# A change to a kernel

A Trainium2 kernel in raw Bass. Each change is traced through the code before it is run; then its result is given, and at the end why.

## The inputs

From the reference program:

~~~python
kernel_name = 'mk_decoder_preln_d1_seqx_r4_6592c0'
~~~

The reference program's inputs, by name, type and shape:

~~~text
x: float32 [32, 100, 256]
ctx_1024: float32 [32, 361, 256]
mask_Bx1x1xS2_if1: int32 [32, 1, 1, 361]
L0_attn_wq: float32 [1024, 256]
L0_attn_wk: float32 [1024, 256]
L0_attn_wv: float32 [1024, 256]
L0_attn_wo: float32 [256, 1024]
L0_xattn_Wq: float32 [256, 256]
L0_xattn_bq: float32 [256]
L0_xattn_Wk: float32 [256, 256]
L0_xattn_bk: float32 [256]
L0_xattn_Wv: float32 [256, 256]
L0_xattn_bv: float32 [256]
L0_xattn_Wo: float32 [256, 256]
L0_xattn_bo: float32 [256]
L0_ffn_centroids: float32 [8, 256]
L0_ffn_w1: float32 [8, 256, 1024]
L0_ffn_b1: float32 [8, 1024]
L0_ffn_w2: float32 [8, 1024, 256]
L0_ffn_b2: float32 [8, 256]
L0_ffn_gamma: float32 [8, 256]
L0_ffn_beta: float32 [8, 256]
~~~

## The kernel

This version passes the check below. Parts that the changes do not touch are left out, as marked.

~~~python
from contextlib import ExitStack
import concourse.bass as bass
from concourse import mybir
F32 = mybir.dt.float32
F32R = mybir.dt.float32r
I32 = mybir.dt.int32
U32 = mybir.dt.uint32
ALU = mybir.AluOpType
ACT = mybir.ActivationFunctionType
AX_X = mybir.AxisListType.X
B, S, D = 32, 100, 256
KD = D // 128
EPS = 1e-5
H1, HD1 = 16, 64
O1 = H1 * HD1
QUAD = 4
QUADS = B // QUAD
QT_TOK = QUAD * S
GH = 4
GB = H1 // GH
GQ = QUAD * GB
ROWS = S * O1 // HD1
NT = O1 // 128
# ... lines 24 to 32 left out
T = 256
# ... lines 34 to 41 left out
def constants(nc, c):
    with nc.semaphore("pool_step") as pool_step, nc.Block() as block:
        @block.gpsimd
        def _(pool):
            pool.memset(c.empty[:, 0:D], 0.0).then_inc(pool_step, 1)
            pool.memset(c.empty[:, D:ROWW], NO_TOKEN).then_inc(pool_step, 1)
            pool.memset(c.ident[:], 0.0).then_inc(pool_step, 1)
# ... lines 49 to 54 left out
            pool.affine_select(out=c.ident[:], in_=c.ident[:], compare_op=ALU.not_equal, fill=1.0, base=0,
                               pattern=[[-1, 128]], channel_multiplier=1).then_inc(pool_step, 1)
            pool.affine_select(out=c.neg_ident[:], in_=c.neg_ident[:], compare_op=ALU.not_equal, fill=-1.0, base=0,
                               pattern=[[-1, 128]], channel_multiplier=1).then_inc(pool_step, 1)
            pool.affine_select(out=c.before[:], in_=c.before[:], compare_op=ALU.is_gt, fill=0.0, base=0,
                               pattern=[[1, S]], channel_multiplier=-1).then_inc(pool_step, 1)
            pool.affine_select(out=c.head_of[:], in_=c.head_of[:], compare_op=ALU.is_ge, fill=0.0, base=0,
                               pattern=[[-HD2, HG]], channel_multiplier=1).then_inc(pool_step, 1)
            pool.wait_ge(pool_step, 12)
            pool.affine_select(out=c.head_of[:], in_=c.head_of[:], compare_op=ALU.is_ge, fill=0.0, base=HD2 - 1,
                               pattern=[[HD2, HG]], channel_multiplier=-1).then_inc(pool_step, 1)
        @block.vector
        def _(dve):
            dve.wait_ge(pool_step, 8)
            dve.tensor_copy(c.ones_r[:], c.ones_f[:])
class Shared:
    pass
def reach(eng, semaphore, value):
    if isinstance(value, int) and value <= 0:
        return
    eng.wait_ge(semaphore, value)
def at_batch(tensor, b, cols):
    if isinstance(b, int):
        return tensor[:, b, cols]
    return tensor[:, bass.ds(b, 1), cols].rearrange("p b d -> p (b d)")
def self_attention(nc, c, x, wqkT, wvT, woT, v_dram, xs):
    with ExitStack() as ctx:
        def sb(name, shape, dt=F32):
            return ctx.enter_context(nc.sbuf_tensor(name, shape, dt))
        def psum(name, shape, dt=F32):
            return ctx.enter_context(nc.psum_tensor(name, shape, dt))
        def sem(name):
            return ctx.enter_context(nc.semaphore(name))
        w_stage = sb("w_stage", [128, 2, KD, O1])
        w_hi = sb("w_hi", [128, 3, KD, O1], F32R)
        w_lo = sb("w_lo", [128, 3, KD, O1], F32R)
        wo_sb = sb("wo_sb", [128, NT, D])
        stats = sb("stats", [S, QUAD, 6])
        mv = sb("mv", [S, QUAD, 2])
        var_eps = sb("var_eps", [S, QUAD])
        rstd = sb("rstd", [S, QUAD])
        xn = sb("xn", [S, QUAD, D])
        x_hi = sb("x_hi", [128, KD, QT_TOK], F32R)
        x_lo = sb("x_lo", [128, KD, QT_TOK], F32R)
        q_t = sb("q_t", [128, 2, ROWS])
        k_t = sb("k_t", [128, 2, ROWS])
        v_tok = sb("v_tok", [S, QUAD, O1])
        v_ext = sb("v_ext", [S, QUAD, H1, HD1 + 1])
# ... lines 103 to 115 stand in the diff
        x_first = sem("x_first")
        x_loaded = sem("x_loaded")
        w_loaded = [sem(f"w_loaded{i}") for i in range(3)]
        w_hi_ready = sem("w_hi_ready")
        w_lo_ready = sem("w_lo_ready")
        wo_loaded = sem("wo_loaded")
        ones_ready = sem("ones_ready")
        stats_ready = sem("stats_ready")
        mv_ready = sem("mv_ready")
        eps_added = sem("eps_added")
        rstd_ready = sem("rstd_ready")
        xn_ready = sem("xn_ready")
        filled = sem("filled")
        drained_act = sem("drained_act")
        drained_dve = sem("drained_dve")
        v_stored = [sem(f"v_stored{i}") for i in range(QUAD)]
        v_loaded = [sem(f"v_loaded{i}") for i in range(QUAD)]
        scores_ready = sem("scores_ready")
        max_ready = sem("max_ready")
        diag_ready = sem("diag_ready")
        shifted_ready = sem("shifted_ready")
        probs_ready = sem("probs_ready")
        pv_ready = sem("pv_ready")
        recip_ready = sem("recip_ready")
        o_ready = sem("o_ready")
        ot_ready = sem("ot_ready")
        ot_copied_act = sem("ot_copied_act")
        ot_copied_dve = sem("ot_copied_dve")
        y_ready = sem("y_ready")
# ... lines 145 to 151 stand in the diff
            for odd in range(2):
                out = dst[64 * odd:64 * odd + 64, :, :].rearrange("p i (s c) -> p i s c", c=H1)[:, :, :, 2 * t + a]
# ... lines 154 to 163 stand in the diff
        block = ctx.enter_context(nc.Block())
        @block.sync
        def _(sp):
            for q in range(QUADS):
                sp.dma_start(c.x[:, QUAD * q:QUAD * (q + 1), 0:D],
                             x[QUAD * q:QUAD * (q + 1)].rearrange("b s d -> s b d")
                             ).then_inc(x_loaded if q else x_first, 16)
            sp.dma_start(wo_sb[:], woT.rearrange("(t p) n -> p t n", p=128)).then_inc(wo_loaded, 16)
            sp.wait_ge(wo_loaded, 16)
            sp.dma_start(xs.rearrange("(k p) d -> p k d", p=128),
                         c.empty[:].unsqueeze(1).to_broadcast([128, SLOTS // 128, ROWW])).then_inc(c.xs_cleared, 16)
            with sp.Fori(0, QUADS) as q:
                for i in range(QUAD):
                    sp.wait_ge(drained_act, q * FILLS + (FX + 2 * i + 2))
                    sp.wait_ge(drained_dve, q * FILLS + (FX + 2 * i + 2))
                    sp.dma_start(v_dram[bass.ds(q * QUAD + i, 1)].rearrange("b s n -> s (b n)"),
                                 v_tok[:, i, :]).then_inc(v_stored[i], 16)
                for i in range(QUAD):
                    sp.wait_ge(v_stored[i], q * 16 + 16)
                    sp.dma_start(v_ext[:, i, :, 0:HD1],
                                 v_dram[bass.ds(q * QUAD + i, 1)].rearrange(
                                     "b s n -> (b s n)").rearrange(
                                     "(h j d) -> j h d", j=S, d=HD1)).then_inc(v_loaded[i], 16)
        @block.scalar
        def _(act):
            for i, (j, w) in enumerate(((2, wvT), (0, wqkT[:, 0:O1]), (1, wqkT[:, O1:2 * O1]))):
                if i >= 2:
                    act.wait_ge(w_lo_ready, i - 1)
                act.dma_start(w_stage[:, i % 2], w.rearrange("(k p) n -> p k n", p=128)).then_inc(w_loaded[i], 16)
                if i == 0:
                    continue
                act.wait_ge(w_loaded[i - 1], 16)
                act.copy(w_hi[:, (i + 1) % 3], w_stage[:, (i - 1) % 2]).then_inc(w_hi_ready, 1)
            act.wait_ge(w_loaded[2], 16)
            act.copy(w_hi[:, 1], w_stage[:, 0]).then_inc(w_hi_ready, 1)
            with act.Fori(0, QUADS) as q:
                for k in range(KD):
                    act.wait_ge(filled, q * FILLS + (k + 1))
                    act.copy(x_hi[:, k], ps_p[k % 2][:, 0:QT_TOK]).then_inc(drained_act, 1)
                for f in range(FX, FV):
                    i, v = (f - FX) // 2, (f - FX) % 2
                    act.wait_ge(filled, q * FILLS + (f + 1))
                    act.copy(v_tok[0:64, i, 512 * v:512 * (v + 1)], ps_p[f % 2][0:64, :]).then_inc(drained_act, 1)
                for f in range(FV, FILLS):
# ... lines 208 to 226 stand in the diff
            pool.memset(v_ext[:, :, :, HD1:HD1 + 1], 1.0).then_inc(ones_ready, 1)
            def inverse_root(q):
                pool.wait_ge(mv_ready, q * QUAD + QUAD)
                pool.sem_inc(pool_passed, 1)
                pool.tensor_scalar(var_eps[:], mv[:, :, 1], EPS, None, ALU.add).then_inc(eps_added, 1)
                pool.wait_ge(eps_added, q + 1)
                pool.tensor_tensor(rstd[:], var_eps[:], c.minus_half[0:S, 0:QUAD], ALU.pow).then_inc(rstd_ready, 1)
            inverse_root(0)
            def quad(q, last):
                for g in range(GQ):
                    pool.wait_ge(max_ready, q * GQ + (g + 1))
                    if g >= 2:
                        pool.wait_ge(shifted_ready, q * GQ + (g - 1))
                    pool.tensor_tensor(diag[:, g % 2],
# ... lines 241 to 247 stand in the diff
            quad(QUADS - 1, True)
        @block.vector
        def _(dve):
            def moments(q):
                for i in range(QUAD):
                    dve.bn_stats(stats[:, i], at_batch(c.x, q * QUAD + i, slice(0, D))).then_inc(stats_ready, 1)
                dve.wait_ge(stats_ready, q * QUAD + QUAD)
                dve.sem_inc(dve_passed, 1)
                for i in range(QUAD):
                    dve.bn_aggr(mv[:, i], stats[:, i]).then_inc(mv_ready, 1)
            def low_bits(i):
                dve.wait_ge(w_hi_ready, i + 1)
                dve.tensor_tensor(w_lo[:, (i + 2) % 3], w_stage[:, i % 2], w_hi[:, (i + 2) % 3].bitcast(F32),
                                  ALU.subtract).then_inc(w_lo_ready, 1)
            dve.wait_ge(x_first, 16)
            moments(0)
            low_bits(0)
            def normalize(q):
                dve.wait_ge(rstd_ready, q + 1)
                for i in range(QUAD):
                    dve.tensor_scalar(xn[:, i], at_batch(c.x, q * QUAD + i, slice(0, D)), mv[:, i, 0:1],
                                      rstd[:, i:i + 1], ALU.subtract, ALU.mult).then_inc(xn_ready, 1)
            normalize(0)
            low_bits(1)
            low_bits(2)
            dve.wait_ge(x_loaded, 16 * (QUADS - 1))
            def quad(q, last):
                for k in range(KD):
                    dve.wait_ge(drained_act, q * FILLS + (k + 1))
                    dve.tensor_tensor(x_lo[:, k], ps_p[k % 2][:, 0:QT_TOK], x_hi[:, k].bitcast(F32),
                                      ALU.subtract).then_inc(drained_dve, 1)
                for f in range(FX, FV):
                    i, v = (f - FX) // 2, (f - FX) % 2
                    dve.wait_ge(filled, q * FILLS + (f + 1))
                    dve.tensor_copy(v_tok[64:S, i, 512 * v:512 * (v + 1)],
                                    ps_p[f % 2][64:S, :]).then_inc(drained_dve, 1)
# ... lines 284 to 322 stand in the diff
            quad(QUADS - 1, True)
        @block.tensor
        def _(pe):
            pe.wait_ge(ones_ready, 1)
            def quad(q):
                pe.wait_ge(xn_ready, q * QUAD + QUAD)
                for k in range(KD):
                    for i in range(QUAD):
                        ins = pe.transpose(ps_p[k % 2][:, S * i:S * (i + 1)], xn[:, i, 128 * k:128 * (k + 1)],
                                           c.ident[0:S, 0:S])
                    ins.then_inc(filled, 1)
                for f in range(FX, FV):
                    i, v = (f - FX) // 2, (f - FX) % 2
                    pe.wait_ge(drained_act, q * FILLS + (f - 1))
                    pe.wait_ge(drained_dve, q * FILLS + (f - 1))
                    if f == FX and isinstance(q, int):
                        pe.wait_ge(w_lo_ready, 1)
                    if f == FX:
                        pe.wait_ge(drained_dve, q * FILLS + KD)
                    for k in range(KD):
                        ins = split3(pe, ps_p[f % 2][0:S, :], x_hi[:, k, S * i:S * (i + 1)],
                                     x_lo[:, k, S * i:S * (i + 1)], w_hi[:, 2, k, 512 * v:512 * (v + 1)],
                                     w_lo[:, 2, k, 512 * v:512 * (v + 1)], k == 0, k == KD - 1)
                    ins.then_inc(filled, 1)
                for f in range(FV, FILLS):
                    t, qk = (f - FV) // 2, (f - FV) % 2
                    if f == FV and isinstance(q, int):
                        pe.wait_ge(w_lo_ready, 3)
                        pe.wait_ge(wo_loaded, 16)
                    pe.wait_ge(drained_act, q * FILLS + (f - 1))
                    pe.wait_ge(drained_dve, q * FILLS + (f - 1))
                    for k in range(KD):
                        ins = split3(pe, ps_p[f % 2][:, 0:QT_TOK], w_hi[:, qk, k, 128 * t:128 * (t + 1)],
                                     w_lo[:, qk, k, 128 * t:128 * (t + 1)], x_hi[:, k], x_lo[:, k],
                                     k == 0, k == KD - 1)
                    ins.then_inc(filled, 1)
# ... lines 359 to 421 stand in the diff
                quad(q)
def paired(eng, emit):
    emit(0, 0, False)
    emit(1, 1, False)
    with eng.Fori(1, B // 2 - 1) as i:
        emit(i * 2, 0, False)
        emit(i * 2 + 1, 1, False)
    emit(B - 2, 0, False)
    emit(B - 1, 1, True)
def row(b):
    return b if isinstance(b, int) else bass.ds(b, 1)
def cross_attention(nc, c, ctx_in, mask, maskT, wq, wk, wv, wo, bq, bk, bv, bo):
    with ExitStack() as ctx:
        def sb(name, shape, dt=F32):
            return ctx.enter_context(nc.sbuf_tensor(name, shape, dt))
        def psum(name, shape, dt=F32):
            return ctx.enter_context(nc.psum_tensor(name, shape, dt))
        def sem(name):
            return ctx.enter_context(nc.semaphore(name))
        KP = KT[0]
        wq_sb = sb("wq2", [128, KD, D])
        wk_st = sb("wk_stage", [128, KD, D])
        wv_st = sb("wv_stage", [128, KD, D])
        wk_hi = sb("wk_hi", [128, KD, D], F32R)
        wk_lo = sb("wk_lo", [128, KD, D], F32R)
        wv_hi = sb("wv_hi", [128, KD, D], F32R)
        wv_lo = sb("wv_lo", [128, KD, D], F32R)
        wo_sb = sb("wo2", [128, KD, D])
        bq_sb = sb("bq", [128, KD])
        bk_sb = sb("bk", [128, KD])
        bv_sb = sb("bv", [KP, D])
        bo_sb = sb("bo", [S, D])
        mask_t = sb("mask_t", [KP, 3, B], I32)
        key_live = sb("key_live", [KP, 3, B])
        key_bias = sb("key_bias", [KP, 3, B])
        mask_i = sb("mask_i", [S, 2, S2], I32)
        mask_f = sb("mask_f", [S, 2, S2])
# ... lines 459 to 474 left out
        v_ext = sb("v_ext2", [KP, 2, 3, H2, 32])
        masked = sb("masked", [S, 2, S2])
        row_max = sb("row_max2", [S, 2, 4])
        diag = sb("diag2", [S, 2, 4, S], F32R)
        probs = sb("probs2", [KP, 2, 3, 4 * S])
        recip = sb("recip2", [S, H2])
        o_raw = sb("o_raw", [128, 4 * S])
        o_norm = sb("o_norm2", [S, D])
        o_t = sb("o_t2", [128, KD * S])
        ps_p = [psum(f"psb_p{i}", [128, 512]) for i in range(2)]
        ps_s = [psum(f"psb_s{i}", [128, 512]) for i in range(2)]
        ps_t = [psum(f"psb_t{i}", [128, 512]) for i in range(2)]
        ps_o = psum("psb_o", [128, 512])
        ps_f = psum("psb_f", [128, 512])
# ... lines 489 to 514 left out
        scores_ready = sem("scores2_ready")
        max_ready = sem("max2_ready")
        diag_ready = sem("diag2_ready")
        shifted_ready = sem("shifted2_ready")
        probs_ready = sem("probs2_ready")
        pv_ready = sem("pv2_ready")
        raw_copied = sem("raw_copied")
        raw_turned = sem("raw_turned")
        recip_ready = sem("recip2_ready")
        o_ready = sem("o2_ready")
        ot_ready = sem("ot2_ready")
        ot_copied = sem("ot2_copied")
        y_ready = sem("y2_ready")
# ... lines 528 to 532 left out
        def bank(pp, f):
            return ps_p[(FILLS * pp + f) % 2]
# ... lines 535 to 542 left out
        def _(sp):
            for dst, src in ((wk_st, wk), (wv_st, wv), (wq_sb, wq), (wo_sb, wo)):
                sp.dma_start(dst[:], src.rearrange("(k p) n -> p k n", p=128)).then_inc(w_loaded, 16)
            sp.dma_start(bq_sb[:], bq).then_inc(w_loaded, 16)
            sp.dma_start(bk_sb[:], bk).then_inc(w_loaded, 16)
            sp.dma_start(bv_sb[:], bv.rearrange("(o n) -> o n", o=1).to_broadcast([KP, D])).then_inc(w_loaded, 16)
            sp.dma_start(bo_sb[:], bo.rearrange("(o n) -> o n", o=1).to_broadcast([S, D])).then_inc(w_loaded, 16)
# ... lines 550 to 552 left out
            def load(pb, p, _):
# ... lines 554 to 564 left out
                sp.dma_start(mask_i[:, p, :], m.to_broadcast([S, S2])).then_inc(mask_loaded[p], 16)
            paired(sp, load)
        @block.gpsimd
        def _(pool):
# ... lines 569 to 571 left out
            pool.memset(v_ext[:, :, :, :, HD2:32], 0.0).then_inc(pad_ready, 1)
# ... lines 573 to 579 left out
            def ln_step(pb):
                pool.wait_ge(mv_ready, pb + 1)
                pool.sem_inc(pool_passed, 1)
                pool.tensor_scalar(var_eps[:], mv[:, 1:2], EPS, None, ALU.add).then_inc(eps_added, 1)
                pool.wait_ge(eps_added, pb + 1)
                pool.tensor_tensor(rstd[:], var_eps[:], c.minus_half[0:S, 0:1], ALU.pow).then_inc(rstd_ready, 1)
            def mask_step(pb, pp):
# ... lines 587 to 591 left out
                pool.tensor_copy(v_ext[:, pp, :, :, HD2:HD2 + 1].rearrange("p k h o -> p k (h o)"),
                                 live.to_broadcast([KP, 3, H2])).then_inc(ones_ready, 1)
            def bo_step(pb):
                pool.wait_ge(xn_ready, pb + 1)
                xb = at_batch(c.x, pb, slice(0, D))
                pool.tensor_tensor(xb, xb, bo_sb[:], ALU.add).then_inc(bo_added, 1)
            def place(pb, pp, g):
                pool.wait_ge(q_split, 2 * pb + 2)
                for src, dst in ((q_hi, qd_hi), (q_lo, qd_lo)):
                    pool.tensor_tensor(dst[:, pp, g], src[:, S * g:S * (g + 1)].unsqueeze(1).to_broadcast([128, HG, S]),
                                       c.head_of[:].unsqueeze(2).to_broadcast([128, HG, S]),
                                       ALU.mult).then_inc(qd_ready, 1)
            def diagonal(b, u):
                pool.wait_ge(max_ready, b * H2 + 4 * (u + 1))
                reach(pool, shifted_ready, b * 12 + 3 * (u - 1))
                pool.tensor_tensor(diag[:, u % 2], c.neg_ident[0:S, 0:S].unsqueeze(1).to_broadcast([S, 4, S]),
                                   row_max[:, u % 2].unsqueeze(2).to_broadcast([S, 4, S]),
# ... lines 609 to 631 left out
        def _(act):
# ... lines 633 to 655 left out
            def exps(b, u, kt):
                if kt == 0:
                    reach(act, pv_ready, b * 4 + (u - 1))
                i = 3 * u + kt
                act.wait_ge(shifted_ready, b * 12 + (i + 1))
                act.sem_inc(act_passed, 1)
                bias = key_bias[0:KT[kt], kt, b:b + 1] if isinstance(b, int) else key_bias[0:KT[kt], kt, bass.ds(b, 1)]
                act.activation(probs[0:KT[kt], u % 2, kt], ps_t[i % 2][0:KT[kt], 0:4 * S], ACT.Exp,
                               bias=bias, scale=HD2 ** -0.5).then_inc(probs_ready, 1)
            def raw_out(b):
                act.wait_ge(pv_ready, b * 4 + 4)
                act.copy(o_raw[:], ps_o[:, 0:4 * S]).then_inc(raw_copied, 1)
            def turned_out(b):
                act.wait_ge(ot_ready, b + 1)
                act.copy(o_t[:], ps_f[:, 0:KD * S]).then_inc(ot_copied, 1)
# ... lines 671 to 701 left out
        def _(dve):
            for j, (hi, lo, st) in enumerate(((wk_hi, wk_lo, wk_st), (wv_hi, wv_lo, wv_st))):
                dve.wait_ge(w_hi_ready, j + 1)
                dve.tensor_tensor(lo[:], st[:], hi[:].bitcast(F32), ALU.subtract).then_inc(w_lo_ready, 1)
            def norm_stats(pb):
                dve.bn_stats(stats[:], at_batch(c.x, pb, slice(0, D))).then_inc(stats_ready, 1)
# ... lines 708 to 710 left out
            def normalize(pb):
                dve.wait_ge(rstd_ready, pb + 1)
                dve.tensor_scalar(xn[:], at_batch(c.x, pb, slice(0, D)), mv[:, 0:1], rstd[:], ALU.subtract,
# ... lines 714 to 725 left out
            def keys(pb, pp):
                for g in range(KD):
                    dve.wait_ge(drained_act, pb * NA + ACT_OF[K0 + g])
                    dve.scalar_tensor_tensor(out=k_lo[:, pp, g], in0=bank(pp, K0 + g)[:, 0:S2E],
                                             scalar=bk_sb[:, g:g + 1], in1=k_hi[:, pp, g].bitcast(F32),
                                             op0=ALU.add, op1=ALU.subtract).then_inc(drained_dve, 1)
            def values(pb, pp):
                for kt in range(3):
                    dve.wait_ge(filled, pb * FILLS + (V0 + kt + 1))
                    n = KT[kt]
                    dve.tensor_tensor(v_ext[0:n, pp, kt, :, 0:HD2],
                                      bank(pp, V0 + kt)[0:n, 0:D].rearrange("p (h d) -> p h d", h=H2),
                                      bv_sb[0:n, :].rearrange("p (h d) -> p h d", h=H2),
                                      ALU.add).then_inc(drained_dve, 1)
            def maximum(b, p, h):
# ... lines 741 to 744 left out
                dve.wait_ge(scores_ready, b * H2 + (h + 1))
                dve.sem_inc(dve_passed, 1)
                dve.tensor_tensor_reduce(masked[:, h % 2], ps_s[h % 2][0:S, 0:S2], mask_f[:, p], 1.0, -3.0e38,
                                         ALU.add, ALU.max,
                                         row_max[:, (h // 4) % 2, h % 4:h % 4 + 1]).then_inc(max_ready, 1)
# ... lines 750 to 752 left out
            def quotients(b):
                o = ps_f[0:S, 0:H2 * 32].rearrange("p (h d) -> p h d", h=H2)
                dve.wait_ge(raw_turned, b + 1)
                dve.reciprocal(recip[:], o[:, :, HD2]).then_inc(recip_ready, 1)
                dve.wait_ge(recip_ready, b + 1)
                dve.tensor_tensor(o_norm[:].rearrange("p (h d) -> p h d", h=H2), o[:, :, 0:HD2],
                                  recip[:].unsqueeze(2).to_broadcast([S, H2, HD2]), ALU.mult).then_inc(o_ready, 1)
            def residual(b):
                dve.wait_ge(y_ready, b + 1)
                dve.wait_ge(bo_added, b + 1)
                xb = at_batch(c.x, b, slice(0, D))
                dve.tensor_tensor(xb, ps_f[0:S, 0:D], xb, ALU.add).then_inc(x2_ready, 1)
# ... lines 765 to 799 left out
        def _(pe):
# ... lines 801 to 804 left out
            def context(pb, pp):
                reach(pe, ctx_loaded[pp], (pb - pp) * 16 + 32)
                for k in range(KD):
                    bank_free(pe, pb, C0 + k)
                    for kt in range(3):
                        ins = pe.transpose(bank(pp, k)[:, KT0[kt]:KT0[kt] + KT[kt]],
                                           c_tok[0:KT[kt], pp, kt, 128 * k:128 * (k + 1)],
                                           c.ident[0:KT[kt], 0:KT[kt]])
                    ins.then_inc(filled, 1)
            def turn_x(pb, pp):
                bank_free(pe, pb, XT)
                pe.wait_ge(xn_ready, pb + 1)
                for k in range(KD):
                    ins = pe.transpose(bank(pp, XT)[:, S * k:S * (k + 1)], xn[:, 128 * k:128 * (k + 1)],
                                       c.ident[0:S, 0:S])
# ... lines 820 to 828 left out
            def keys(pb, pp):
                pe.wait_ge(drained_dve, pb * ND + DVE_OF[1])
                for g in range(KD):
                    bank_free(pe, pb, K0 + g)
                    for k in range(KD):
                        cols = slice(128 * g, 128 * (g + 1))
# ... lines 835 to 837 left out
            def values(pb, pp):
                for kt in range(3):
                    bank_free(pe, pb, V0 + kt)
                    rows = slice(KT0[kt], KT0[kt] + KT[kt])
# ... lines 842 to 845 left out
            def scores(b, p, h):
# ... lines 847 to 850 left out
                reach(pe, max_ready, b * H2 + (h - 1))
                pe.matmul(ps_s[h % 2][0:S, 0:S2E], qd_hi[:, p, h // HG, h % HG, :], k_hi[:, p, h // HG],
                          start=True, stop=True).then_inc(scores_ready, 1)
            def shifted(b, p, u, kt):
                if u == 0 and kt == 0:
                    pe.wait_ge(drained_dve, b * ND + DVE_OF[K0 + 1])
                g, heads = u // 2, slice(4 * (u % 2), 4 * (u % 2) + 4)
                i, n = 3 * u + kt, KT[kt]
                reach(pe, probs_ready, b * 12 + (i - 1))
                rows = slice(KT0[kt], KT0[kt] + n)
                out = ps_t[i % 2][0:n, 0:4 * S]
                split3(pe, out, k_hi[:, p, g, rows], k_lo[:, p, g, rows],
                       qd_hi[:, p, g, heads].rearrange("p h s -> p (h s)"),
                       qd_lo[:, p, g, heads].rearrange("p h s -> p (h s)"), True, False)
                if kt == 0:
                    pe.wait_ge(diag_ready, b * 4 + (u + 1))
                pe.matmul(out, c.ones_r[0:S, 0:n], diag[:, u % 2].rearrange("p h s -> p (h s)"),
                          start=False, stop=True).then_inc(shifted_ready, 1)
            def weighted(b, p, u):
# ... lines 870 to 873 left out
                for kt in range(3):
                    pe.wait_ge(probs_ready, b * 12 + (3 * u + kt + 1))
                    n = KT[kt]
                    for h in range(4):
                        ins = pe.matmul(ps_o[32 * h:32 * (h + 1), S * u:S * (u + 1)], v_ext[0:n, p, kt, 4 * u + h, :],
                                        probs[0:n, u % 2, kt, S * h:S * (h + 1)], start=(kt == 0), stop=(kt == 2))
                ins.then_inc(pv_ready, 1)
            def turn_raw(b):
                pe.wait_ge(raw_copied, b + 1)
                reach(pe, x2_ready, b)
                for u in range(4):
                    ins = pe.transpose(ps_f[0:S, 128 * u:128 * (u + 1)], o_raw[:, S * u:S * (u + 1)], c.ident[:])
                ins.then_inc(raw_turned, 1)
            def turn_out(b):
                pe.wait_ge(o_ready, b + 1)
                for k in range(KD):
                    ins = pe.transpose(ps_f[:, S * k:S * (k + 1)], o_norm[:, 128 * k:128 * (k + 1)],
                                       c.ident[0:S, 0:S])
                ins.then_inc(ot_ready, 1)
            def project(b):
                pe.wait_ge(ot_copied, b + 1)
                for k in range(KD):
                    ins = pe.matmul(ps_f[0:S, 0:D], o_t[:, S * k:S * (k + 1)], wo_sb[:, k, :],
                                    start=(k == 0), stop=(k == KD - 1))
                ins.then_inc(y_ready, 1)
# ... lines 899 to 960 left out
def route(nc, c, centT, xs):
    with ExitStack() as ctx:
        def sb(name, shape, dt=F32):
            return ctx.enter_context(nc.sbuf_tensor(name, shape, dt))
        def psum(name, shape, dt=F32):
            return ctx.enter_context(nc.psum_tensor(name, shape, dt))
# ... lines 967 to 995 left out
        ps_x = [psum(f"psc_x{i}", [128, 512]) for i in range(4)]
        ps_a = [psum(f"psc_a{i}", [128, 512]) for i in range(2)]
        ps_b = psum("psc_b", [128, 512])
        ps_n = psum("psc_n", [128, 512])
# ... lines 1000 to 1020 left out
        def _(pool):
            pool.iota(c.x[:, :, D:ROWW].rearrange("s b o -> s (b o)"), pattern=[[S, B]], base=0, channel_multiplier=1,
                      allow_small_or_imprecise_dtypes=True).then_inc(tables_ready, 1)
            pool.iota(first_w[:], pattern=[[-1, E]], base=E, channel_multiplier=0,
# ... lines 1025 to 1027 left out
            pool.iota(steps[:], pattern=[[T, MAXT]], base=0, channel_multiplier=0,
                      allow_small_or_imprecise_dtypes=True).then_inc(tables_ready, 1)
            pool.iota(tile_no[:], pattern=[[1, TILES + 1]], base=0, channel_multiplier=0,
                      allow_small_or_imprecise_dtypes=True).then_inc(tables_ready, 1)
            pool.wait_ge(mv_ready, B)
            pool.tensor_scalar(var_eps[:], mv[:, :, 1], EPS, None, ALU.add).then_inc(eps_added, 1)
# ... lines 1034 to 1052 left out
        def _(pe):
            def turn(q):
# ... lines 1055 to 1057 left out
                for k in range(KD):
                    for i in range(QUAD):
                        ins = pe.transpose(ps_x[2 * (q % 2) + k][:, S * i:S * (i + 1)],
                                           feats[:, q % 2, i, 128 * k:128 * (k + 1)], c.ident[0:S, 0:S])
# ... lines 1062 to 1082 left out
        def _(dve):
# ... lines 1084 to 1109 left out
            def over_e(t):
                return t.unsqueeze(2).to_broadcast([S, B, E])
            def over_b(t):
                return t.unsqueeze(1).to_broadcast([S, B, E])
# ... lines 1114 to 1118 left out
            link(dve.tensor_tensor(best[:], best[:], over_b(nan_w[:]), ALU.add))
# ... lines 1120 to 1123 left out
            src, step, k = totals, 1, 0
            while step < B:
                dst = scan[k % 2]
                dve.tensor_copy(dst[:, 0:step], src[:, 0:step])
                link(dve.tensor_tensor(dst[:, step:B], src[:, step:B], src[:, 0:B - step], ALU.add))
                src, step, k = dst, 2 * step, k + 1
            link(dve.tensor_tensor(more[:], src[:, B - 1].unsqueeze(2).to_broadcast([S, E, MAXT]),
                                   steps[:].unsqueeze(1).to_broadcast([S, E, MAXT]), ALU.is_gt))
            link(dve.tensor_reduce(n_tiles[:], more[:], AX_X, ALU.add))
            end, step, j = n_tiles, 1, 0
            while step < E:
                dst = ends[j % 2]
                dve.tensor_copy(dst[:, 0:step], end[:, 0:step])
                link(dve.tensor_tensor(dst[:, step:E], end[:, step:E], end[:, 0:E - step], ALU.add))
# ... lines 1138 to 1140 left out
            link(dve.tensor_tensor(pos[:], src[:], totals[:], ALU.subtract))
            link(dve.tensor_tensor(pos[:], ps_b[0:S, 0:B * E].rearrange("p (b e) -> p b e", e=E), pos[:], ALU.add))
            link(dve.tensor_tensor(pos[:], pos[:], over_b(start[:]), ALU.add))
            link(dve.tensor_tensor(pos[:], pos[:], onehot[:], ALU.mult))
            link(dve.tensor_reduce(slot_f[:], pos[:], AX_X, ALU.add))
            dve.tensor_copy(slot[:], slot_f[:]).then_inc(slot_ready, 1)
            link(dve.tensor_tensor(past[:], end[0:1].unsqueeze(1).to_broadcast([1, TILES + 1, E]),
                                   tile_no[:].unsqueeze(2).to_broadcast([1, TILES + 1, E]), ALU.is_le))
            link(dve.tensor_reduce(expert_f[:], past[:], AX_X, ALU.add))
            link(dve.tensor_scalar(expert_f[:], expert_f[:], float(E - 1), None, ALU.min))
            dve.tensor_copy(c.tile_expert[:], expert_f[:])
def experts(nc, c, xs, w1, w2, gamma, beta, b1, b2, centroids, out):
    with ExitStack() as ctx:
        def sb(name, shape, dt=F32):
            return ctx.enter_context(nc.sbuf_tensor(name, shape, dt))
        def psum(name, shape, dt=F32):
            return ctx.enter_context(nc.psum_tensor(name, shape, dt))
# ... lines 1158 to 1184 left out
        ps_x = psum("psd_x", [128, KD * T])
        ps_h = [psum(f"psd_h{i}", [128, 512]) for i in range(4)]
        ps_y = [psum(f"psd_y{i}", [128, 512]) for i in range(NH)]
# ... lines 1188 to 1211 left out
        y_ready = sem("y4_ready")
# ... lines 1213 to 1227 left out
        def _(sp):
            def load_rows(j, p):
                reach(sp, xf_ready, j - 1)
                reach(sp, token_ready, j - 1)
                src = xs[j * T:(j + 1) * T, :] if isinstance(j, int) else xs[bass.ds(j * T, T), :]
                sp.dma_start(rows[:, p], src.rearrange("(t r) d -> r t d", r=128)).then_inc(rows_loaded[p], 16)
# ... lines 1234 to 1237 left out
            sp.dma_start(cen[:], centroids.rearrange("(o e) d -> o e d", o=1).to_broadcast([128, E, D])
                         ).then_inc(tables, 16)
            sp.dma_start(b2_sb[:], b2.rearrange("(o e) d -> o e d", o=1).to_broadcast([128, E, D])
# ... lines 1241 to 1252 left out
        def _(pool):
            def inverse_root(n):
                pool.wait_ge(mv_ready, n * NH + NH)
                pool.sem_inc(pool_passed, 1)
                pool.tensor_scalar(var_eps[:], mv[:, :, 1], EPS, None, ALU.add).then_inc(eps_added, 1)
                pool.wait_ge(eps_added, n + 1)
                pool.tensor_tensor(rstd[:], var_eps[:], c.minus_half[:, 0:NH], ALU.pow).then_inc(rstd_ready, 1)
            def prepare(j, p):
# ... lines 1261 to 1263 left out
                pool.tensor_tensor(xf[:, p], rows[:, p, :, 0:D], feats[:], ALU.add).then_inc(xf_ready, 1)
# ... lines 1265 to 1308 left out
        def _(dve):
            dve.wait_ge(tables, 16 * 5)
            def moments(n, src):
                for t in range(NH):
                    dve.bn_stats(stats[:, t], src[:, t, 0:D]).then_inc(stats_ready, 1)
# ... lines 1314 to 1317 left out
            def normalize(n, dst, src, ready):
                dve.wait_ge(rstd_ready, n + 1)
                for t in range(NH):
                    ins = dve.tensor_scalar(dst[:, t], src[:, t, 0:D], mv[:, t, 0:1], rstd[:, t:t + 1], ALU.subtract,
# ... lines 1322 to 1335 left out
            def weigh(j, p):
                e = expert_of(dve, j)
                reach(dve, ez_ready, j)
                dve.tensor_tensor(prod[:], feats[:], cen[:, bass.ds(e, 1), :].to_broadcast([128, NH, D]),
                                  ALU.mult).then_inc(prod_ready, 1)
                dve.wait_ge(prod_ready, j + 1)
                dve.tensor_reduce(z[:], prod[:], AX_X, ALU.add).then_inc(z_ready, 1)
# ... lines 1343 to 1347 left out
                dve.tensor_scalar(ez[:], ez[:], 1.0, None, ALU.add).then_inc(alpha_step, 1)
                dve.wait_ge(alpha_step, 2 * j + 1)
                dve.reciprocal(alpha[:, p], ez[:]).then_inc(alpha_step, 1)
# ... lines 1351 to 1354 left out
            def step(j, p, last):
# ... lines 1356 to 1358 left out
                for f in range(1, NF, 2):
# ... lines 1360 to 1362 left out
                    dve.tensor_scalar(hid[:, f], ps_h[f % 4][:, 0:T], b1_sb[:, f, bass.ds(e, 1)], 0.0, ALU.add,
# ... lines 1364 to 1374 left out
                for t in range(NH):
                    dve.wait_ge(y_filled, NH * j + (t + 1))
                    dve.tensor_tensor(y[:, t], ps_y[t][:, 0:D], b2_sb[:, bass.ds(e, 1), :].rearrange(
                        "p o d -> p (o d)"), ALU.add).then_inc(y_ready, 1)
                for t in range(NH):
                    dve.wait_ge(y_ready, NH * j + (t + 1))
                    dve.scalar_tensor_tensor(out=res[:, p, t], in0=y[:, t], scalar=alpha[:, p, t:t + 1],
                                             in1=xf[:, p, t], op0=ALU.mult, op1=ALU.add).then_inc(res_ready, 1)
            over_tiles(dve, step)
        @block.tensor
        def _(pe):
            def turn(j, p):
                pe.wait_ge(xhat_ready, j + 1)
                reach(pe, h_in_ready, j)
                for k in range(KD):
                    for t in range(NH):
                        ins = pe.transpose(ps_x[:, T * k + 128 * t:T * k + 128 * (t + 1)],
                                           xhat[:, t, 128 * k:128 * (k + 1)], c.ident[:])
                ins.then_inc(turned, 1)
            turn(0, 0)
            def step(j, p, last):
# ... lines 1396 to 1407 left out
                reach(pe, y_ready, NH * j)
# ... lines 1409 to 1414 left out
def build(nc, ins, out):
    c = Shared()
    with ExitStack() as ctx:
        def sb(name, shape, dt=F32):
            return ctx.enter_context(nc.sbuf_tensor(name, shape, dt))
        c.x = sb("x_all", [S, B, ROWW])
        c.ident = sb("ident", [128, 128])
        c.neg_ident = sb("neg_ident", [128, 128])
        c.ones_f = sb("ones_f", [128, 128])
        c.ones_r = sb("ones_r", [128, 128], F32R)
        c.before = sb("before", [S, S])
# ... lines 1426 to 1428 left out
        xs = nc.dram_tensor("routed_rows", (SLOTS, ROWW), F32, kind="Internal").ap()
# ... lines 1430 to 1471 left out
    arrays, ins = {}, {}
# ... lines 1473 to 1475 left out
        ins[name] = nc.dram_tensor(f"in_{name}", v.shape, _mybir.dt.from_np(v.dtype), kind="ExternalInput").ap()
# ... lines 1477 to 1480 left out
~~~

## The check

Each version is built for the chip and then run in the instruction-level simulator with its race detector on. The run must end, and the outputs must be finite and agree with the reference within bounds. A version can fail by a data race, a semaphore race, a deadlock, NaN or inf, wrong values, a read of memory that it has not written, or a refusal by the build. The simulator fills memory that was never written with NaN and refuses most reads of bytes that still belong to an earlier tile.

## Change 1, to the kernel above

~~~diff
--- before.py
+++ after.py
@@ -103,13 +103,13 @@
         row_max = sb("row_max", [S, 2, GH])
         diag = sb("diag", [S, 2, GH, S], F32R)
         probs = sb("probs", [S, 2, GH * S])
-        recip = sb("recip", [S, GH])
+        recip = sb("recip", [S, 2, GH])
         o_norm = sb("o_norm", [S, 2, GH * HD1])
         o_t = sb("o_t", [128, 2, ROWS // 2])
         ps_p = [psum(f"ps_p{i}", [128, 512]) for i in range(2)]
         ps_s = [psum(f"ps_s{i}", [128, 512]) for i in range(2)]
         ps_t = [psum(f"ps_t{i}", [128, 512]) for i in range(2)]
-        ps_o = psum("ps_o", [128, 512])
+        ps_o = [psum("ps_o", [128, 512]), ps_p[1]]
         ps_ot = psum("ps_ot", [128, 512])
         dve_passed = sem("dve_passed_a")
         pool_passed = sem("pool_passed_a")
@@ -145,7 +145,16 @@
         x1_ready = sem("x1_ready")
         FX, FV = KD, KD + 2 * QUAD
         FILLS = FV + 2 * NT
-        TAIL = 4
+        ROUNDS = GQ // 2
+        TAIL = 3
+        def batch_of(g):
+            return 2 * (g // (2 * GB)) + g % 2
+        def quarter_of(g):
+            return g % (2 * GB) // 2
+        def in_round(r):
+            return (2 * r, 2 * r + 1) if 0 <= r < ROUNDS else ()
+        def last_round_of_pair(r):
+            return 0 <= r < ROUNDS and r % GB == GB - 1
         def spread(copy, f, a):
             t, dst = (f - FV) // 2, (q_t if (f - FV) % 2 == 0 else k_t)
             src = ps_p[f % 2][64 * a:64 * a + 64, 0:QT_TOK].rearrange("p (i s) -> p i s", s=S)
@@ -154,10 +163,10 @@
                 ins = copy(out, src[:, odd::2, :])
             return ins
         def copy_ot(copy, g, a):
-            src = ps_ot[64 * a:64 * a + 64, 0:2 * S].rearrange("p (w k two) -> p w k two", w=2, two=2)
+            src = ps_ot[64 * a:64 * a + 64, 2 * S * (g % 2):2 * S * (g % 2 + 1)].rearrange("p (w k two) -> p w k two", w=2, two=2)
             for odd in range(2):
-                base = (g % GB) * GH * S // 2
-                out = o_t[64 * odd:64 * odd + 64, (g // GB) % 2, base:base + GH * S // 2].rearrange(
+                base = quarter_of(g) * GH * S // 2
+                out = o_t[64 * odd:64 * odd + 64, g % 2, base:base + GH * S // 2].rearrange(
                     "p (w a k) -> p w a k", w=2, a=2)[:, :, a, :]
                 ins = copy(out, src[:, :, :, odd])
             return ins
@@ -208,19 +217,17 @@
                     act.wait_ge(filled, q * FILLS + (f + 1))
                     ins = spread(act.copy, f, 0)
                     ins.then_inc(drained_act, 1)
-                for j in range(GQ + TAIL):
-                    if 0 <= j - 1 < GQ:
-                        g = j - 1
+                for r in range(ROUNDS + TAIL):
+                    for g in in_round(r - 1):
                         act.wait_ge(shifted_ready, q * GQ + (g + 1))
                         if g >= 2:
                             act.wait_ge(pv_ready, q * GQ + (g - 1))
                         act.activation(probs[:, g % 2], ps_t[g % 2][0:S, 0:GH * S], ACT.Exp,
                                        scale=HD1 ** -0.5).then_inc(probs_ready, 1)
-                    if 0 <= j - 3 < GQ:
-                        g = j - 3
+                    for g in in_round(r - 2):
                         act.wait_ge(ot_ready, q * GQ + (g + 1))
-                        if g >= 2 * GB and g % GB == 0:
-                            act.wait_ge(y_ready, q * QUAD + (g // GB - 1))
+                        if g == 2 * GB:
+                            act.wait_ge(y_ready, q * QUAD + 2)
                         copy_ot(act.copy, g, 0).then_inc(ot_copied_act, 1)
         @block.gpsimd
         def _(pool):
@@ -241,7 +248,7 @@
                                        c.neg_ident[0:S, 0:S].unsqueeze(1).to_broadcast([S, GH, S]),
                                        row_max[:, g % 2].unsqueeze(2).to_broadcast([S, GH, S]),
                                        ALU.mult).then_inc(diag_ready, 1)
-                    if g == 6 and not last:
+                    if g == 7 and not last:
                         inverse_root(q + 1)
             with pool.Fori(0, QUADS - 1) as q:
                 quad(q, False)
@@ -284,39 +291,38 @@
                 for f in range(FV, FILLS):
                     dve.wait_ge(filled, q * FILLS + (f + 1))
                     spread(dve.tensor_copy, f, 1).then_inc(drained_dve, 1)
-                for j in range(GQ + TAIL):
-                    if j < GQ:
-                        g = j
+                for r in range(ROUNDS + TAIL):
+                    for g in in_round(r):
                         dve.wait_ge(scores_ready, q * GQ + (g + 1))
                         if g >= 2:
                             dve.wait_ge(diag_ready, q * GQ + (g - 1))
                         dve.reduce_max(row_max[:, g % 2], ps_s[g % 2][0:S, 0:GH * S].rearrange(
                             "p (h j) -> p h j", h=GH), AX_X).then_inc(max_ready, 1)
-                    if 0 <= j - 2 < GQ:
-                        g = j - 2
+                    for g in in_round(r - 2):
                         dve.wait_ge(pv_ready, q * GQ + (g + 1))
-                        o = ps_o[0:S, 0:GH * (HD1 + 1)].rearrange("p (h d) -> p h d", h=GH)
-                        dve.reciprocal(recip[:], o[:, :, HD1]).then_inc(recip_ready, 1)
+                        o = ps_o[g % 2][0:S, 0:GH * (HD1 + 1)].rearrange("p (h d) -> p h d", h=GH)
+                        dve.reciprocal(recip[:, g % 2], o[:, :, HD1]).then_inc(recip_ready, 1)
                         dve.wait_ge(recip_ready, q * GQ + (g + 1))
                         if g >= 2:
                             dve.wait_ge(ot_ready, q * GQ + (g - 1))
                         dve.tensor_tensor(o_norm[:, g % 2].rearrange("p (h d) -> p h d", h=GH), o[:, :, 0:HD1],
-                                          recip[:].unsqueeze(2).to_broadcast([S, GH, HD1]),
+                                          recip[:, g % 2].unsqueeze(2).to_broadcast([S, GH, HD1]),
                                           ALU.mult).then_inc(o_ready, 1)
-                    if 0 <= j - 3 < GQ:
-                        g = j - 3
+                    for g in in_round(r - 3):
+                        if last_round_of_pair(r - 3):
+                            i = batch_of(g)
+                            dve.wait_ge(y_ready, q * QUAD + (i + 1))
+                            xb = at_batch(c.x, q * QUAD + i, slice(0, D))
+                            dve.tensor_tensor(xb, ps_p[0][0:S, D * (i % 2):D * (i % 2 + 1)], xb,
+                                              ALU.add).then_inc(x1_ready, 1)
+                    for g in in_round(r - 2):
                         dve.wait_ge(ot_ready, q * GQ + (g + 1))
-                        if g >= 2 * GB and g % GB == 0:
-                            dve.wait_ge(y_ready, q * QUAD + (g // GB - 1))
+                        if g == 2 * GB:
+                            dve.wait_ge(y_ready, q * QUAD + 2)
                         copy_ot(dve.tensor_copy, g, 1).then_inc(ot_copied_dve, 1)
-                    if 0 <= j - 4 < GQ and (j - 4) % GB == GB - 1:
-                        i = (j - 4) // GB
-                        dve.wait_ge(y_ready, q * QUAD + (i + 1))
-                        xb = at_batch(c.x, q * QUAD + i, slice(0, D))
-                        dve.tensor_tensor(xb, ps_p[i % 2][0:S, 0:D], xb, ALU.add).then_inc(x1_ready, 1)
-                    if j == 6 and not last:
+                    if r == 3 and not last:
                         moments(q + 1)
-                    if j == 9 and not last:
+                    if r == 5 and not last:
                         normalize(q + 1)
             with dve.Fori(0, QUADS - 1) as q:
                 quad(q, False)
@@ -359,63 +365,64 @@
                 pe.wait_ge(drained_act, q * FILLS + FILLS)
                 pe.wait_ge(drained_dve, q * FILLS + FILLS)
                 def head(src, g, h):
-                    i, lo = g // GB, 64 * ((g // GB) % 2)
-                    r = ((g % GB) * GH + h) * S
+                    i = batch_of(g)
+                    lo, r = 64 * (i % 2), (quarter_of(g) * GH + h) * S
                     return src[lo:lo + 64, i // 2, r:r + S]
-                for j in range(GQ + TAIL):
-                    if j < GQ:
-                        g = j
-                        if g >= 2:
-                            pe.wait_ge(max_ready, q * GQ + (g - 1))
-                        for h in range(GH):
+                for r in range(ROUNDS + TAIL):
+                    pair = in_round(r)
+                    if pair and r >= 1:
+                        pe.wait_ge(max_ready, q * GQ + 2 * r)
+                    for h in range(GH):
+                        for g in pair:
                             ins = pe.matmul(ps_s[g % 2][0:S, S * h:S * (h + 1)], head(q_t, g, h), head(k_t, g, h),
                                             start=True, stop=True)
-                        ins.then_inc(scores_ready, 1)
-                    if 0 <= j - 1 < GQ:
-                        g = j - 1
+                            if h == GH - 1:
+                                ins.then_inc(scores_ready, 1)
+                    for g in in_round(r - 2):
+                        i = batch_of(g)
+                        if quarter_of(g) == 0:
+                            pe.wait_ge(v_loaded[i], q * 16 + 16)
+                        pe.wait_ge(probs_ready, q * GQ + (g + 1))
                         if g >= 2:
-                            pe.wait_ge(probs_ready, q * GQ + (g - 1))
+                            pe.wait_ge(o_ready, q * GQ + (g - 1))
                         for h in range(GH):
+                            ins = pe.matmul(ps_o[g % 2][0:S, (HD1 + 1) * h:(HD1 + 1) * (h + 1)],
+                                            probs[:, g % 2, S * h:S * (h + 1)],
+                                            v_ext[:, i, quarter_of(g) * GH + h, :], start=True, stop=True)
+                        ins.then_inc(pv_ready, 1)
+                    pair = in_round(r - 1)
+                    if pair and r >= 2:
+                        pe.wait_ge(probs_ready, q * GQ + 2 * (r - 1))
+                    for h in range(GH):
+                        for g in pair:
                             pe.matmul(ps_t[g % 2][0:S, S * h:S * (h + 1)], head(k_t, g, h), head(q_t, g, h),
                                       start=(h == 0), stop=False, skip_group_check=True)
+                    for g in pair:
                         pe.wait_ge(diag_ready, q * GQ + (g + 1))
-                        ins = pe.matmul(ps_t[g % 2][0:S, 0:GH * S], c.ones_r[0:S, 0:S],
-                                        diag[:, g % 2].rearrange("p h j -> p (h j)"), start=False, stop=True,
-                                        skip_group_check=True)
-                        ins.then_inc(shifted_ready, 1)
-                    if 0 <= j - 2 < GQ:
-                        g = j - 2
-                        if g % GB == 0:
-                            pe.wait_ge(v_loaded[g // GB], q * 16 + 16)
-                        pe.wait_ge(probs_ready, q * GQ + (g + 1))
-                        if g >= 1:
-                            pe.wait_ge(o_ready, q * GQ + g)
-                        for h in range(GH):
-                            ins = pe.matmul(ps_o[0:S, (HD1 + 1) * h:(HD1 + 1) * (h + 1)],
-                                            probs[:, g % 2, S * h:S * (h + 1)],
-                                            v_ext[:, g // GB, (g % GB) * GH + h, :], start=True, stop=True)
-                        ins.then_inc(pv_ready, 1)
-                    if 0 <= j - 3 < GQ:
-                        g = j - 3
+                        pe.matmul(ps_t[g % 2][0:S, 0:GH * S], c.ones_r[0:S, 0:S],
+                                  diag[:, g % 2].rearrange("p h j -> p (h j)"), start=False, stop=True,
+                                  skip_group_check=True).then_inc(shifted_ready, 1)
+                    for g in in_round(r - 3):
+                        if last_round_of_pair(r - 3):
+                            i = batch_of(g)
+                            pe.wait_ge(ot_copied_act, q * GQ + (2 * (r - 3) + 2))
+                            pe.wait_ge(ot_copied_dve, q * GQ + (2 * (r - 3) + 2))
+                            if i >= 2:
+                                pe.wait_ge(x1_ready, q * QUAD + (i - 1))
+                            heads = o_t[:, i % 2, :].rearrange("p (s t) -> p t s", t=NT)
+                            for t in range(NT):
+                                ins = pe.matmul(ps_p[0][0:S, D * (i % 2):D * (i % 2 + 1)], heads[:, t, :],
+                                                wo_sb[:, t, :], start=(t == 0), stop=(t == NT - 1))
+                            ins.then_inc(y_ready, 1)
+                    for g in in_round(r - 2):
                         pe.wait_ge(o_ready, q * GQ + (g + 1))
-                        if g >= 1:
-                            pe.wait_ge(ot_copied_act, q * GQ + g)
-                            pe.wait_ge(ot_copied_dve, q * GQ + g)
+                        if g >= 2:
+                            pe.wait_ge(ot_copied_act, q * GQ + (g - 1))
+                            pe.wait_ge(ot_copied_dve, q * GQ + (g - 1))
                         for w in range(2):
-                            ins = pe.transpose(ps_ot[:, S * w:S * (w + 1)], o_norm[:, g % 2, 128 * w:128 * (w + 1)],
-                                               c.ident[0:S, 0:S])
+                            ins = pe.transpose(ps_ot[:, 2 * S * (g % 2) + S * w:2 * S * (g % 2) + S * (w + 1)],
+                                               o_norm[:, g % 2, 128 * w:128 * (w + 1)], c.ident[0:S, 0:S])
                         ins.then_inc(ot_ready, 1)
-                    if 0 <= j - 4 < GQ and (j - 4) % GB == GB - 1:
-                        i = (j - 4) // GB
-                        pe.wait_ge(ot_copied_act, q * GQ + (j - 3))
-                        pe.wait_ge(ot_copied_dve, q * GQ + (j - 3))
-                        if i >= 2:
-                            pe.wait_ge(x1_ready, q * QUAD + (i - 1))
-                        heads = o_t[:, i % 2, :].rearrange("p (s t) -> p t s", t=NT)
-                        for t in range(NT):
-                            ins = pe.matmul(ps_p[i % 2][0:S, 0:D], heads[:, t, :], wo_sb[:, t, :],
-                                            start=(t == 0), stop=(t == NT - 1))
-                        ins.then_inc(y_ready, 1)
                 pe.wait_ge(x1_ready, q * QUAD + QUAD)
             quad(0)
             with pe.Fori(1, QUADS) as q:
~~~

### Trace

1. Hunks in order.
- `recip` becomes [S, 2, GH].
- `ps_o` becomes `[psum("ps_o"), ps_p[1]]`: odd groups write PV into the `ps_p[1]` bank.
- New `ROUNDS` = 8, `TAIL` = 3, and helpers `batch_of`, `quarter_of`, `in_round`, `last_round_of_pair`.
- `copy_ot` reads `ps_ot` columns 200·(g%2) to 200·(g%2+1), and writes `o_t` slot g%2 at base `quarter_of(g)`·200.
- ACT loop runs by rounds: exp for round r-1, `copy_ot` for round r-2; the `y_ready` wait is only at g = 8.
- Pool: `inverse_root(q+1)` moves to g = 7.
- DVE loop runs by rounds: max, reciprocal and `o_norm`, residual from `ps_p[0]` columns D·(i%2), `copy_ot`; `moments` at r = 3, `normalize` at r = 5.
- PE loop runs by rounds: interleaved scores, PV into `ps_o[g%2]`, shifted, projection into `ps_p[0]` halves, transposes into `ps_ot` halves.

2. Indices. GH = 4, GB = 4, GQ = 16. `batch_of`: g = 0..7 gives 0,1,0,1,…; g = 8..15 gives 2,3,2,3,…. `quarter_of`: g = 0,1 → 0; g = 6,7 → 3; g = 8,9 → 0. Each (batch, quarter) pair occurs once, and `batch_of(g) % 2 == g % 2`, so the `o_t` slot g%2 matches `o_t[:, i % 2]`. `last_round_of_pair` holds for rounds 3 and 7, so the projection runs at r = 6 and r = 10; `range(11)` includes 10. PSUM tensors are still 8, `ps_o` needs 260 columns of 512, and `ps_ot` needs 400 of 512. All in bounds.

3. Row tiles in scores. `head` uses `lo = 64 * (i % 2)`, so consecutive matmuls alternate between row tile 0 and row tile 64. Could two row tiles write one bank? g even writes `ps_s[0]` from rows 0–63 and g odd writes `ps_s[1]` from rows 64–127. The same split holds for `ps_t`. The full-row `ones_r` matmul into `ps_t[g%2]` follows `pe.wait_ge(diag_ready…)`, as in the old code order. Each head matmul of the pair targets its own bank.

4. `ps_s` reuse. PE at round r waits `max_ready >= q*16 + 2r`, which covers both maxima of round r-1 (g = 2r-2, 2r-1). `scores_ready` counts g = 2r at h = 3, then g = 2r+1. DVE reads `ps_s[0]` while PE may still write `ps_s[1]`, a different bank. `ps_t`: `probs_ready >= 2(r-1)` covers both exps of round r-2. `probs` reuse: ACT waits `pv_ready >= g-1`, which is PV of g-2. These close.

5. `ps_o[1]` = `ps_p[1]`. The first write, PV g = 1 at r = 2, comes after `drained_act` and `drained_dve >= q*FILLS + FILLS`. Later PV writes wait `o_ready >= g-1`, the `o_norm` read of g-2 in the same bank. The next quad's transposes into `ps_p[1]` follow `x1_ready >= q*4+4`. That is incremented on DVE at r = 10, after g = 15's `o_norm`. PE also waited `o_ready >= 16` before the g = 15 transpose. The projection has left `ps_p[1]`, so nothing else uses it.

6. Projection and residual in `ps_p[0]`, r = 6, g = 6, 7, i = 0, 1. PE writes columns 0:256 (8 matmuls, `y_ready` → 1), then for i = 1 columns 256:512. The waits before i = 1 are `ot_copied_act` and `ot_copied_dve >= 8`, already met for i = 0. `if i >= 2` is false, so there is no `x1_ready` wait. DVE: `dve.wait_ge(y_ready, q * QUAD + (i + 1))` = 1, then it reads `ps_p[0][0:S, 0:256]`. `ps_p[0]` is [128, 512] fp32, one 2 KiB bank. Does anything hold the i = 1 matmuls until that read ends, or hold the read until they end? No printed line does. DVE at r = 6 first waits `pv_ready` for g = 8, 9 and `ot_ready >= 7, 8`, all issued on PE before the projection. So the read on partitions 0–99 is unordered with PE writes to the same bank and quadrants. The Trainium skill, "PSUM — Partial Sum Buffer", states that two engines on one bank × quadrant collide even at disjoint columns, and that guards go by bank, not by address. This is a bank conflict. The data itself would be right, because `start=True` clears bits and not data.

7. The same place at r = 10. For i = 2 the wait is `x1_ready >= 1`, the read of half 0, while the i = 1 read of half 1 is not named there. PE has meanwhile waited on later DVE counts such as `o_ready`, so that one is ordered. For i = 3 the wait is `x1_ready >= 2`, so the i = 2 read (`y_ready >= 3`) is again unordered with the i = 3 matmuls.

8. `ps_ot` halves, r = 2. PE waits `o_ready >= 1`, transposes g = 0 into columns 0:200 (`ot_ready` → 1), waits `o_ready >= 2`, and transposes g = 1 into 200:400. ACT waits `ot_ready >= 1` and reads partitions 0–63, columns 0:200. DVE does both `o_norm` ops, waits `ot_ready >= 1`, and reads partitions 64–127, columns 0:200. The g = 1 transpose writes all 128 partitions of the same bank. For g = 1 there is no `ot_copied` wait, since `g >= 2` is false. So the g = 0 copies and the g = 1 transpose are unordered in one bank. In general, transpose g waits `ot_copied >= g-1`, which is the copy of g-2 only; the copy of g-1 in the other half stays free to overlap. The old `ot_copied >= g` wait that covered the whole bank is gone. This conflict occurs at r = 2 of quad 0, earlier than step 6.

9. Deadlock check. PE r: scores need max of r-1 (DVE r-1). PV of round r-2 needs exp (ACT r-1), which needs shifted (PE r-1). Shifted needs diag, which needs max of r-1 and shifted of g-2. Transposes need `o_ready` from DVE r, which needs PV of PE r and `ot_ready` of g-2 (PE r-1). At r = 6: the PE projection needs `ot_copied >= 8` from r = 5, and the g = 8 copy waits `y_ready >= 2` from PE r = 6, which is issued before the transposes. The DVE residual precedes `copy_ot`. Pool after g = 7 waits `mv_ready` from DVE r = 3, which follows the max of g = 7. `normalize` at r = 5 needs `rstd_ready`, which Pool gives before diag 8. No cycle.

10. Other checks. `o_t` slot 1 at g = 9 follows the g = 8 wait `y_ready >= 2` in each engine's stream, so both projections are done. `recip[:, g%2]` is rewritten after `ot_ready >= g-1` of an earlier step and `pv_ready`. PV g waited `o_ready >= g-1`, so the read of g-2 is complete. `v_loaded[i]` is waited at quarter 0 for each of the four batches. `xn` is rewritten at r = 5, long after the `filled` counts.

11. Weighing. Byte-level ordering holds everywhere traced, the values would be right, and no hang appears. Two new unordered accesses share a PSUM bank: PE's `ps_ot` transposes against the ACT and DVE copies (step 8, met first), and the projection against the residual in `ps_p[0]` (steps 6 and 7). No semaphore orders them on any schedule. Whether the detector works per bank or per byte is not shown, and the Trainium skill does not say. The check counts a bank conflict as a data race, so the forecast is a race at `ps_ot` in the first quad.

Verdict before the run: it fails with a data race (chance of passing: 14 in 100).

### Result

The version failed with a data race.

~~~text
PsumBankConflict: PSUM bank conflict (core 0): DVE READ(ps_ot) and the earlier PE WRITE(ps_ot) both use PSUM bank 7, partitions 64-95, and nothing orders them: the earlier instruction is PE instruction #208 and engine DVE is only synchronized with PE instructions through #206.
Prior Instruction I-1578 :  PE Matmult out=[dt.float32@ps_ot_set+300:[[512, 128], [1, 100]]] in=[dt.float32@ident_set:[[128, 100], [1, 100]], dt.float32@o_norm_set+384:[[512, 100], [1, 128]]] start_tensor_calc=True stop_tensor_calc=True is_transpose=True tile_size=(128, 128) tile_position=(0, 0)  update:S[ot_ready]++1
Current Instruction I-786 : DVE TensorCopy wait:S[ot_ready]>=R[DVE_tmp_749] out=[dt.float32@o_t_set+50:[[1600, 64], [100, 2], [1, 50]]] in=[dt.float32@ps_ot_set+32768:[[512, 64], [2, 100]]] 
~~~

## Trying a fix

Step 8 found it: PE write #208 is the odd group's transpose (`ps_ot` columns 300-399), the DVE read the even group's copy (columns 0-199, partitions 64-127), ordered only through #206. Steps 6 and 7 name the same slip in `ps_p[0]`, mended here too.

~~~diff
--- before.py
+++ after.py
@@ -226,5 +226,5 @@
                                        scale=HD1 ** -0.5).then_inc(probs_ready, 1)
                     for g in in_round(r - 2):
-                        act.wait_ge(ot_ready, q * GQ + (g + 1))
+                        act.wait_ge(ot_ready, q * GQ + (g - g % 2 + 2))
                         if g == 2 * GB:
                             act.wait_ge(y_ready, q * QUAD + 2)
@@ -312,10 +312,10 @@
                         if last_round_of_pair(r - 3):
                             i = batch_of(g)
-                            dve.wait_ge(y_ready, q * QUAD + (i + 1))
+                            dve.wait_ge(y_ready, q * QUAD + (i - i % 2 + 2))
                             xb = at_batch(c.x, q * QUAD + i, slice(0, D))
                             dve.tensor_tensor(xb, ps_p[0][0:S, D * (i % 2):D * (i % 2 + 1)], xb,
                                               ALU.add).then_inc(x1_ready, 1)
                     for g in in_round(r - 2):
-                        dve.wait_ge(ot_ready, q * GQ + (g + 1))
+                        dve.wait_ge(ot_ready, q * GQ + (g - g % 2 + 2))
                         if g == 2 * GB:
                             dve.wait_ge(y_ready, q * QUAD + 2)
@@ -418,6 +418,6 @@
                         pe.wait_ge(o_ready, q * GQ + (g + 1))
                         if g >= 2:
-                            pe.wait_ge(ot_copied_act, q * GQ + (g - 1))
-                            pe.wait_ge(ot_copied_dve, q * GQ + (g - 1))
+                            pe.wait_ge(ot_copied_act, q * GQ + (g - g % 2))
+                            pe.wait_ge(ot_copied_dve, q * GQ + (g - g % 2))
                         for w in range(2):
                             ins = pe.transpose(ps_ot[:, 2 * S * (g % 2) + S * w:2 * S * (g % 2) + S * (w + 1)],
~~~

Both copies of a round now wait for both transposes, and the next round's transposes wait for all four copies. Both residual reads wait for both projections. No cycle appears: DVE finishes both `o_norm` writes before it copies, and PE projects both batches without needing either residual of that pair. The two halves of each bank stay in use. The remaining risk is a semaphore race or another conflict that the first one hid. Chance of passing: 83 in 100.

The patched version passed the check.

The pass confirms that no conflict is left in `ps_ot` or `ps_p[0]` on the simulated run; the patched version was not run on a chip. It cures the fault. It gives up the overlap of one group's copies with its partner's transposes, and of the first residual with the second projection, which cannot be had on the same quadrants of one bank. The message names only the DVE read, and no hunk was tested alone, so the code, not a message, shows the need of the `y_ready` hunk, of ACT's `ot_ready` wait and of the raised `ot_copied_act` wait. The raised `ot_copied_dve` wait adds no order, as the hindsight shows.

## Why change 1 failed

The rule is to guard PSUM by bank × quadrant, not by address. It comes from the Trainium skill, "PSUM — Partial Sum Buffer", and the check enforces it. Before the change, every later transpose waited for `ot_copied_act` and `ot_copied_dve` up to `q * GQ + g`, all earlier copies, and neighbouring batches projected into different banks.

A chip is harmed where the two accesses overlap: that page reports `PSUM_COLLISION` and wrong reads even at disjoint columns.

The trace in hindsight. Step 8 decided it: it found the unordered g = 0 copy and g = 1 transpose in `ps_ot` and ranked them first. Its general sentence, that the copy of g-1 stays free to overlap, is too wide for even g: there the DVE copy of g-1 comes before `o_norm` of g in DVE's order, and PE waits for that `o_norm` by `pe.wait_ge(o_ready, q * GQ + (g + 1))`. For even g only the ACT copy can be left free.

Step 6's "The data itself would be right" and step 11's "the values would be right" are false for a chip where the accesses overlap: the PSUM page says colliding readers mostly get wrong data.

The message settles step 11's doubt: the detector goes by bank and partition range, since the columns it names are disjoint. The `ps_p[0]` conflict of steps 6 and 7 was not reached in the failing run; the patched version closes it. Its wait `x1_ready >= 1` for i = 2 stays, and step 7 is right that later `o_ready` waits order the i = 1 read. Step 3 closed the `ones_r` matmul on "as in the old code order", not on a rule, and the pass settles nothing there for the chip.

To carry over. When a change double-buffers inside one PSUM bank by column halves, check that each access by TensorE, ScalarE or VectorE is ordered against every access by another of these engines to that bank and quadrant, reads and writes alike, including those to the other half.
